# A change to a kernel

A Trainium2 kernel in Tile for eight cores. Each change is traced through the code before it is run; then its result is given, and at the end why.

## The inputs

From the reference program:

~~~python
kernel_name = 'mk_conv_preact_d4_conv_nchw2048_r4_1588b6'
~~~

The reference program's inputs, by name, type and shape, before any split over the cores:

~~~text
x: bfloat16 [4, 512, 16, 32]
L0_conv_gate_w: bfloat16 [8, 512]
L0_conv_w1: bfloat16 [8, 1024, 512]
L0_conv_w2: bfloat16 [8, 512, 1024]
L0_conv_w3: bfloat16 [8, 1024, 512]
L1_conv_w3: bfloat16 [512, 1, 3]
L1_conv_w7: bfloat16 [512, 1, 7]
L1_conv_w15: bfloat16 [512, 1, 15]
L1_conv_w_mix: bfloat16 [32, 96]
L2_conv_w3: bfloat16 [512, 1, 3]
L2_conv_w7: bfloat16 [512, 1, 7]
L2_conv_w15: bfloat16 [512, 1, 15]
L2_conv_w_mix: bfloat16 [32, 96]
L3_conv_w3: bfloat16 [512, 1, 3]
L3_conv_w7: bfloat16 [512, 1, 7]
L3_conv_w15: bfloat16 [512, 1, 15]
L3_conv_w_mix: bfloat16 [32, 96]
~~~

## The kernel

This version passes the check below.

~~~python
import contextlib
import numpy as np
import concourse.bass as bass
from concourse import mybir
from concourse.libnrt import PhysicalAddress, get_dma_mask_from_physical, logical_to_physical_core_id
BF = mybir.dt.bfloat16
F32 = mybir.dt.float32
I32 = mybir.dt.int32
U32 = mybir.dt.uint32
ALU = mybir.AluOpType
ACT = mybir.ActivationFunctionType
AX = mybir.AxisListType
GROUPS = [list(range(8))]
NT = 2048
D = 512
F = 1024
W = 96
TL = 32
CAP = 640
LEAD = 128
HP = LEAD + CAP
TAPS = (3, 7, 15)
JB = (2, 3, 5)
JU = (6, 10, 18)
J4 = (8, 12, 20)
NN = 76
NH = 12
NTOK = 304
NWARM = 4
def input_shard_spec():
    return {}
def _consts():
    p = np.arange(128)
    cb = np.zeros((128, 512), np.float32)
    cb[:, 0:128] = np.eye(128)
    cb[:, 128:256] = (p[:, None] > p[None, :])
    cb[:, 256:384] = 1.0
    cb[:, 384:512] = p[None, :]
    cf = np.zeros((128, 193), np.float32)
    cf[80:, 136] = 1.0
    cf[:, 0:128] = (p[:, None] // 16 == p[None, :] // 16) / 16.0
    cf[:, 128:136] = np.arange(8)[None]
    cf[:, 137:193] = -(np.arange(8)[None, :] > np.arange(7)[:, None]).astype(np.float32).reshape(1, 56)
    return cb, cf
def kernel(tc, ins, outs, dbg=None):
    nc = tc.nc
    V, S, PE, GP, SY = nc.vector, nc.scalar, nc.tensor, nc.gpsimd, nc.sync
    xin = ins["x"][:, :, :, :].rearrange("b t h d -> (b t) (h d)")
    cbn, cfn = _consts()
    import ml_dtypes
    btab = nc.inline_tensor(cbn.astype(ml_dtypes.bfloat16), name="btab")
    ftab = nc.inline_tensor(cfn, name="ftab")
    import ml_dtypes
    hm = np.zeros((8, 128, NN), np.float32)
    hm[0::2, :, 0:NH] = 1e28
    htab = nc.inline_tensor(hm.reshape(8, 128 * NN).astype(ml_dtypes.bfloat16), name="htab")
    with contextlib.ExitStack() as es:
        cp = es.enter_context(tc.sbuf_pool(name="cp", bufs=1))
        wk = es.enter_context(tc.sbuf_pool(name="wk", bufs=2))
        ps = es.enter_context(tc.psum_pool(name="ps", bufs=2))
        pid_s = SY.partition_id()
        pid_v = V.partition_id()
        ET = mybir.EngineType
        es.enter_context(tc.manual_schedule(engines={ET.PE, ET.Activation, ET.DVE, ET.Pool, ET.SP}))
        def evac(eng, out, in_):
            (S.copy if eng == "S" else V.tensor_copy)(out=out, in_=in_)
        x_own = cp.tile([128, 3, D], BF, name="x_own")
        SY.dma_start(x_own[:, 1:3, :], xin[bass.ds(pid_s * 256, 256), :].rearrange("(b p) d -> p b d", p=128))
        perm = cp.tile([128, 128], BF, name="perm")
        cb = cp.tile([128, 512], BF, name="cb")
        S.dma_start(cb[:], btab[:, :])
        cf = cp.tile([128, 193], F32, name="cf")
        S.dma_start(cf[:], ftab[:, :])
        gate = cp.tile([8, D], BF, name="gate")
        SY.dma_start(gate[:], ins["L0_conv_gate_w"][:, :])
        ident, tri, ones, iot = (cb[:, 128 * i:128 * i + 128] for i in range(4))
        gsum = cf[:, 0:128]
        iota8 = cf[:, 128:136]
        junk = cp.tile([128, 512], BF, name="junk")
        V.memset(junk[:], 0.0)
        xc = [cp.tile([128, 2, HP], BF, name=f"xc{z}", tag=("Sel", "xd")[z]) for z in range(2)]
        for z in range(2):
            V.memset(xc[z][:].rearrange("p c n -> p (c n)").bitcast(F32), 0.0)
        mhalf = cp.tile([128, 4], F32, name="mhalf")
        V.memset(mhalf[:], -0.5)
        onesn = cp.tile([128, 128], BF, name="onesn")
        GP.memset(onesn[:], 1.0 / 8192.0)
        epst = cp.tile([128, 1], F32, name="epst")
        GP.memset(epst[:], 1e-5)
        actw = wk.tile([128, 1], F32, name="actw")
        S.activation(out=actw[:], in_=mhalf[:, 0:1], func=ACT.Silu)
        w1r = cp.tile([128, 8, D], BF, name="w1r", tag="rawA")
        w32r = cp.tile([128, 2, 4096], BF, name="w32r", tag="rawBC")
        w3r = w32r[:, 0].rearrange("p (b d) -> p b d", b=8)
        w2r = w32r[:, 1].rearrange("p (b f) -> p b f", b=4)
        for w_, nm in ((w1r[:], "L0_conv_w1"), (w3r, "L0_conv_w3")):
            for h in range(2):
                SY.dma_start(w_[:, 4 * h:4 * h + 4, :], ins[nm][bass.ds(pid_s, 1), 512 * h:512 * h + 512, :].rearrange("o (b p) d -> p (o b) d", p=128))
        SY.dma_start(x_own[:, 0, :], xin[bass.ds((pid_s * 256 + (NT - 128)) % NT, 128), :])
        wmix = cp.tile([32, 3, 96], BF, name="wmix")
        traw = cp.tile([128, 3, 100], BF, name="traw")
        ROFF = (0, 12, 40)
        SOFF = (0, 24, 64)
        for l in range(3):
            SY.dma_start(wmix[:, l, :], ins[f"L{l+1}_conv_w_mix"][:, :])
            for s, k in enumerate(TAPS):
                SY.dma_start(traw[:, l, ROFF[s]:ROFF[s] + 4 * k].rearrange("p (h k) -> p h k", k=k), ins[f"L{l+1}_conv_w{k}"][:, :, :].rearrange("(h p) o k -> p h (o k)", p=128))
        def late_loads():
            SY.dma_start(hold[:], xs[1][0:1, 7, 1, :])
            SY.dma_start(w2r, ins["L0_conv_w2"][bass.ds(pid_s, 1), :, :].rearrange("o (b p) f -> p (o b) f", p=128))
            SY.dma_start(hbig[:], htab[bass.ds(pid_s, 1), :].rearrange("o (p f) -> (o p) f", p=128))
        hold = cp.tile([1, W], BF, name="hold")
        hbig = cp.tile([128, NN], BF, name="hbig")
        xs = [cp.tile([128, 8, 2, W], BF, name=f"xs{z}", tag=f"xs{z}") for z in range(2)]
        xr = [cp.tile([128, 8, 2, W], BF, name=f"xr{z}", tag=f"xr{z}") for z in range(2)]
        cnts = cp.tile([128, 8], BF, name="cnts")
        cnta = cp.tile([128, 8, 8], BF, name="cnta")
        ccx = tc.collective(replica_groups=GROUPS, shared_outs=[xr[0][:], xr[1][:], cnta[:]], sems=3)
        cc = ccx.__enter__()
        RP = cp.tile([128, 4, 3, 136], BF, name="RP")
        GP.memset(RP[:], 0.0)
        Ts = {}
        TAGS = {(1, 0): "w3T", (1, 1): "w2T", (2, 0): "xs0", (2, 1): "w1T", (2, 2): "rawBC"}
        def t_alloc(l, s, eng=GP):
            T = Ts[l, s] = cp.tile([128, 16, J4[s], 32], BF, name=f"T{l}{s}", tag=TAGS.get((l, s), f"T{l}{s}"))
            eng.memset(T[:, :, 0:2, :], 0.0)
        wup = ps.tile([128, 512], F32, name="wup", tag="Y")
        def warm(n, w=512):
            for _ in range(n):
                PE.matmul(wup[:, 0:w], lhsT=junk[:, 0:128], rhs=junk[:, 0:w], start=True, stop=True)
        for a in range(4):
            V.tensor_copy(out=perm[:, 32 * a:32 * a + 32], in_=cb[:, 32 * (3 - a):32 * (3 - a) + 32])
        warm(8)
        t_alloc(0, 2)
        gT = cp.tile([128, 4, 8], BF, name="gT")
        sg = cp.tile([128, 8], F32, name="sg")
        mrn = cp.tile([128, 3, 3], F32, name="mrn")
        Mk = cp.tile([128, 3, 8], BF, name="Mk")
        Wg = cp.tile([128, 3, 8], F32, name="Wg")
        def gating(bs, first):
            n = len(bs)
            sl_ = slice(bs[0], bs[0] + n)
            def t(name, shape, dt=F32):
                return wk.tile([128, n] + shape, dt, name=f"{name}{n}", bufs=1)
            xtp = ps.tile([128, 8, 128], BF, name="xtp", tag="Y")
            for i, b in enumerate(bs):
                for c in range(4):
                    PE.transpose(xtp[:, i * 4 + c, :], x_own[:, b, 128 * c:128 * c + 128], ident)
            xT = wk.tile([128, 8, 128], BF, name="xT", bufs=1)
            me = t("me", [2])
            if first:
                gtp = ps.tile([128, 4, 8], BF, name="gtp", tag="sm")
                for c in range(4):
                    PE.transpose(gtp[:, c, :], gate[:, 128 * c:128 * c + 128], ident[0:8, 0:8])
                scr = wk.tile([128, D], BF, name="scr", bufs=1)
                S.activation(out=scr[:], in_=x_own[:, 2, :], func=ACT.Copy, scale=1.0 / D, accum_out=me[:, 1, 0:1])
                S.activation(out=scr[:], in_=x_own[:, 2, :], func=ACT.Square, scale=D ** -0.5, accum_out=me[:, 1, 1:2])
            for i in range(n):
                S.copy(out=xT[:, 4 * i:4 * i + 4, :], in_=xtp[:, 4 * i:4 * i + 4, :])
            st6 = t("st6", [6])
            mv = t("mv", [2])
            V.bn_stats(out=st6[:, 0, :], in_=x_own[:, bs[0], :])
            V.bn_aggr(out=mv[:, 0, :], in_=st6[:, 0, :])
            V.tensor_copy(out=me[:, 0:1, 0], in_=mv[:, 0:1, 0])
            V.tensor_tensor(out=me[:, 0:1, 1], in0=mv[:, 0:1, 0], in1=mv[:, 0:1, 0], op=ALU.mult)
            V.tensor_tensor(out=me[:, 0:1, 1], in0=me[:, 0:1, 1], in1=mv[:, 0:1, 1], op=ALU.add)
            if first:
                V.tensor_copy(out=gT[:], in_=gtp[:])
            yield
            gps = ps.tile([128, 2 * n], F32, name="gps", tag="sm")
            PE.matmul(gps[:], lhsT=gsum, rhs=me[:].rearrange("p b k -> p (b k)"), start=True, stop=True)
            gm = t("gm", [2])
            V.tensor_copy(out=gm[:].rearrange("p b k -> p (b k)"), in_=gps[:])
            var = t("var", [])
            V.tensor_tensor(out=var[:], in0=gm[:, :, 0], in1=gm[:, :, 0], op=ALU.mult)
            V.tensor_scalar(out=mrn[:, sl_, 0], in0=gm[:, :, 0], scalar1=-1.0, scalar2=None, op0=ALU.mult)
            V.scalar_tensor_tensor(out=var[:], in0=gm[:, :, 1], scalar=1e-5, in1=var[:], op0=ALU.add, op1=ALU.subtract)
            GP.tensor_tensor(out=mrn[:, sl_, 1], in0=var[:], in1=mhalf[:, 0:n], op=ALU.pow)
            if not first:
                yield
            else:
                GP.tensor_tensor(out=mrn[:, sl_, 2], in0=mrn[:, sl_, 0], in1=mrn[:, sl_, 1], op=ALU.mult)
                sgp = ps.tile([128, 8], F32, name="sgp", tag="sm")
                for c in range(4):
                    PE.matmul(sgp[:], lhsT=ones, rhs=gT[:, c, :], start=(c == 0), stop=(c == 3))
                V.tensor_copy(out=sg[:], in_=sgp[:])
                wpiece(w1r, w1T, 0, 0, "S")
            lg = ps.tile([128, 3, 8], F32, name="lg", tag="sm")
            for i in range(n):
                for c in range(4):
                    PE.matmul(lg[:, i, :], lhsT=xT[:, i * 4 + c, :], rhs=gT[:, c, :], start=(c == 0), stop=(c == 3))
            m8 = t("m8", [8])
            ix = t("ix", [8], U32)
            lc = t("lc", [8])
            for i, b in enumerate(bs):
                V.scalar_tensor_tensor(out=lc[:, i, :], in0=sg[:], scalar=mrn[:, b, 0:1], in1=lg[:, i, :], op0=ALU.mult, op1=ALU.add)
            for i, b in enumerate(bs):
                V.max(out=m8[:, i, :], in_=lc[:, i, :])
            for i, b in enumerate(bs):
                V.max_index(out=ix[:, i, :], in_max=m8[:, i, :], in_values=lc[:, i, :])
            yield
            tk = t("tk", [2, 8])
            V.tensor_tensor(out=tk[:], in0=iota8.unsqueeze(1).unsqueeze(1).broadcast_to([128, n, 2, 8]), in1=ix[:, :, 0:2].unsqueeze(3).broadcast_to([128, n, 2, 8]), op=ALU.is_equal)
            V.tensor_tensor(out=Mk[:, sl_, :], in0=tk[:, :, 0, :], in1=tk[:, :, 1, :], op=ALU.add)
            yield
            if not first:
                V.tensor_tensor(out=mrn[:, sl_, 2], in0=mrn[:, sl_, 0], in1=mrn[:, sl_, 1], op=ALU.mult)
            yield
            dd = t("dd", [])
            V.tensor_tensor(out=dd[:], in0=m8[:, :, 0], in1=m8[:, :, 1], op=ALU.subtract)
            V.tensor_tensor(out=dd[:], in0=dd[:], in1=mrn[:, sl_, 1], op=ALU.mult)
            th = t("th", [])
            S.activation(out=th[:], in_=dd[:], func=ACT.Tanh, scale=0.5)
            yield
            gw = t("gw", [2])
            for k in range(2):
                V.tensor_scalar(out=gw[:, :, k], in0=th[:], scalar1=0.5 - k, scalar2=0.5, op0=ALU.mult, op1=ALU.add)
            V.tensor_tensor(out=tk[:], in0=tk[:], in1=gw[:].unsqueeze(3).broadcast_to([128, n, 2, 8]), op=ALU.mult)
            V.tensor_tensor(out=Wg[:, sl_, :], in0=tk[:, :, 0, :], in1=tk[:, :, 1, :], op=ALU.add)
            yield
        w1T = cp.tile([128, 4, F], BF, name="w1T", tag="w1T")
        w3T = cp.tile([128, 4, F], BF, name="w3T", tag="w3T")
        w2T = cp.tile([128, 8, D], BF, name="w2T", tag="w2T")
        def wpiece(wr, wT, h, c2, eng):
            tp = ps.tile([128, 2, 512], BF, name="tpw", tag="A", bufs=4)
            for c in range(2):
                for j in range(4):
                    PE.transpose(tp[:, c, 128 * j:128 * j + 128], wr[:, 4 * h + j, 128 * (2 * c2 + c):128 * (2 * c2 + c) + 128], ident)
            evac(eng, wT[:, 2 * c2:2 * c2 + 2, 512 * h:512 * h + 512], tp[:])
        def w2piece(i, eng):
            tp = ps.tile([128, 1024], BF, name="tpw2", tag="Y")
            for f in range(2):
                for db in range(4):
                    PE.transpose(tp[:, 512 * f + 128 * db:512 * f + 128 * db + 128], w2r[:, db, 128 * (2 * i + f):128 * (2 * i + f) + 128], ident)
            evac(eng, w2T[:, 2 * i:2 * i + 2, :].rearrange("p f d -> p (f d)"), tp[:])
        G0 = gating([1, 2], True)
        next(G0)
        next(G0)
        xn0 = cp.tile([128, 2, D], BF, name="xn0")
        for b in range(2):
            GP.tensor_scalar(out=xn0[:, b, :], in0=x_own[:, 1 + b, :], scalar1=mrn[:, 1 + b, 1:2], scalar2=mrn[:, 1 + b, 2:3], op0=ALU.mult, op1=ALU.add)
        wpiece(w1r, w1T, 0, 1, "S")
        wpiece(w1r, w1T, 1, 0, "S")
        next(G0)
        SC = ps.tile([128, 3, 8], F32, name="SC", tag="sm")
        PE.matmul(SC[:, 1:3, :], lhsT=tri, rhs=Mk[:, 1:3, :], start=True, stop=False, skip_group_check=True)
        PE.matmul(SC[:, 1, :], lhsT=ones, rhs=Mk[:, 2, :], start=False, stop=True, skip_group_check=True)
        cntp = ps.tile([128, 8], F32, name="cntp", tag="sm")
        for b in (1, 2):
            PE.matmul(cntp[:], lhsT=ones, rhs=Mk[:, b, :], start=(b == 1), stop=(b == 2))
        S.copy(out=cnts[:], in_=cntp[:])
        inc_c = cc.remote_dma_broadcast_einops(cnta[:], cnts[:], remote_sem=cc.sems[2], repeat="R p f -> S p R f")
        wpiece(w1r, w1T, 1, 1, "S")
        sla = wk.tile([128, 2, 8], F32, name="sla", bufs=1)
        V.tensor_scalar(out=sla[:], in0=Mk[:, 1:3, :], scalar1=1000.0, scalar2=float(W - 1 - 1000), op0=ALU.mult, op1=ALU.add)
        next(G0)
        sl2 = wk.tile([128, 16, 2], BF, name="sl2", bufs=1)
        V.tensor_tensor(out=sl2[:], in0=sla[:].rearrange("p b e -> p (b e)").unsqueeze(2).broadcast_to([128, 16, 2]), in1=SC[:, 1:3, :].rearrange("p b e -> p (b e)").unsqueeze(2).broadcast_to([128, 16, 2]), op=ALU.subtract)
        P = cp.tile([128, 2, 8, W], BF, name="P", tag="P")
        for b in range(2):
            V.tensor_tensor(out=P[:, b].rearrange("p e (x y) -> p e x y", y=2),
                            in0=iot[:, 0:W].rearrange("p (x y) -> p x y", y=2).unsqueeze(1).broadcast_to([128, 8, W // 2, 2]),
                            in1=sl2[:, 8 * b:8 * b + 8, :].unsqueeze(2).broadcast_to([128, 8, W // 2, 2]), op=ALU.is_equal)
        if True:
            incs = []
            for z in range(2):
                dps = [ps.tile([128, 4 * W], F32, name="dp", tag="Y") for _ in range(2)] + [ps.tile([128, 4 * W], F32, name="dpa", tag="A", bufs=4) for _ in range(2)]
                for b in range(2):
                    for ci in range(2):
                        c = 2 * z + ci
                        for eh in range(2):
                            PE.matmul(dps[2 * ci + eh][:], lhsT=xn0[:, b, 128 * c:128 * c + 128], rhs=P[:, b, 4 * eh:4 * eh + 4, :].rearrange("p e w -> p (e w)"), start=(b == 0), stop=(b == 1))
                for ci in range(2):
                    for eh in range(2):
                        evac("SV"[eh], xs[z][:, 4 * eh:4 * eh + 4, ci, :], dps[2 * ci + eh][:].rearrange("p (e w) -> p e w", w=W))
                incs.append(cc.remote_dma_broadcast_einops(xr[z][:].rearrange("p s c w -> p s (c w)"), xs[z][:].rearrange("p s c w -> p s (c w)"), remote_sem=cc.sems[z], rearrange="R P S F -> S P R F"))
            cc.wait_inc(cc.sems[2], inc_c, acquire=[cnta[:]])
            for z in range(2):
                cc.wait_inc(cc.sems[z], incs[z], acquire=[xr[z][:]])
        ccx.__exit__(None, None, None)
        sfx = wk.tile([128, 7, 8], F32, name="sfx", bufs=1)
        V.scalar_tensor_tensor(out=sfx[:], in0=cnta[:, :, bass.ds(pid_v, 1)].rearrange("p s o -> p o s").broadcast_to([128, 7, 8]), scalar=float(W),
                               in1=cf[:, 137:193].rearrange("p (d s) -> p d s", d=7), op0=ALU.min, op1=ALU.mult)
        sfr = wk.tile([128, 7], F32, name="sfr", bufs=1)
        V.tensor_reduce(out=sfr[:], in_=sfx[:], axis=AX.X, op=ALU.add)
        qi = cp.tile([128, 7], I32, name="qi")
        V.tensor_scalar(out=qi[:], in0=sfr[:], scalar1=float(HP - 128), scalar2=0.0, op0=ALU.add, op1=ALU.max)
        late_loads()
        for b in range(4):
            for s, K in enumerate(TAPS):
                GP.tensor_copy(out=RP[:, b, :, SOFF[s]:SOFF[s] + 4 * JU[s]].rearrange("p l (h u) -> p l h u", u=JU[s])[:, :, :, b:b + K],
                               in_=traw[:, :, ROFF[s]:ROFF[s] + 4 * K].rearrange("p l (h k) -> p l h k", k=K))
        for h in range(2):
            for c2 in range(2):
                wpiece(w3r, w3T, h, c2, "SV"[c2])
        _, qv = nc.values_load_multi_w_load_instructions(qi[0:1, :], engines=(ET.DVE, ET.PE), min_val=0, max_val=HP - 128, skip_runtime_bounds_check_because="qi is clamped at 0 and is HP - 128 less a sum of counts")
        for z in range(2):
            for d in range(7, -1, -1):
                V.tensor_copy(out=xc[z][:, :, 32:HP][:, :, bass.ds(qv[d], W)] if d < 7 else xc[z][:, :, HP - W:HP], in_=xr[z][:, d])
        G1 = gating([0], False)
        next(G1)
        wsel = cp.tile([128, 4, 408, 2], BF, name="wsel")
        def taps(h4):
            tp = ps.tile([128, 512], F32, name="tapp", tag="Y")
            for b in range(4):
                PE.matmul(tp[32 * b:32 * b + 32, 0:408], lhsT=ident[:, 32 * h4:32 * h4 + 32], rhs=RP[:, b].rearrange("p l n -> p (l n)"), start=True, stop=True, skip_group_check=True)
            S.copy(out=wsel[:, h4], in_=tp[:, 0:408].unsqueeze(2).broadcast_to([128, 408, 2]))
        wmT = cp.tile([128, 3, 3, 32], BF, name="wmT")
        mp = ps.tile([128, 9, 32], F32, name="mp", tag="sm")
        for i in range(9):
            for b in range(4):
                PE.matmul(mp[32 * b:32 * b + 32, i, :], lhsT=wmix[:, i // 3, 32 * (i % 3):32 * (i % 3) + 32], rhs=ident[0:32, 0:32], start=(i == 0), stop=(i == 8), skip_group_check=True)
        S.copy(out=wmT[:].rearrange("p l i c -> p (l i) c"), in_=mp[:])
        rel = cp.tile([128, 3, 8], F32, name="rel")
        late = cp.tile([128, 3, 8], BF, name="late")
        lred = cp.tile([128, 1], F32, name="lred")
        full = cp.tile([128, 1], I32, name="full")
        yr2 = cp.tile([128, 4096], BF, name="yr2", tag="rawA")
        ys2 = cp.tile([128, 4096], BF, name="ys2", tag="w1T")
        YC = ((0, 256), (256, 128), (384, 128))
        ZC = ((0, 0), (0, 1), (1, 0), (2, 0))
        yr, ys = ([t_[:, 8 * c0:8 * (c0 + cw)].rearrange("p (e c) -> p e c", e=8) for c0, cw in YC] for t_ in (yr2, ys2))
        Sel = cp.tile([128, 8, 4, NN], BF, name="Sel", tag="Sel")
        sTb = {1: cp.tile([128, 8, 128], BF, name="sT1", tag="P"), 2: cp.tile([128, 8, 128], BF, name="sT2", tag="xs1"), 0: cp.tile([128, 8, 128], BF, name="sT0")}
        def sel_build(b, e4):
            for e in range(e4 * 4, e4 * 4 + 4):
                V.tensor_scalar(out=sTb[b][:, e, :], in0=iot, scalar1=rel[:, b, e:e + 1], scalar2=Wg[:, b, e:e + 1], op0=ALU.is_equal, op1=ALU.mult)
        def sel_piece(b, e4, eng):
            tp = ps.tile([128, 4, 128], BF, name="tp", tag="A", bufs=4)
            for k in range(4):
                PE.transpose(tp[:, k, :], sTb[b][:, e4 * 4 + k, :], ident)
            n0, n1, t0 = (0, NH, 80) if b == 0 else (NH + 32 * (b - 1), NH + 32 * b, 0)
            evac(eng, Sel[:, e4 * 4:e4 * 4 + 4, :, n0:n1], tp[:, :, t0:].rearrange("p e (n a) -> p e a n", a=4))
        t_alloc(0, 1)
        t_alloc(0, 0)
        t_alloc(1, 2)
        cch = tc.collective(replica_groups=GROUPS, shared_outs=[yr2[:]], sems=3)
        ccy = cch.__enter__()
        def t_chunks(l, eng, s, hs=range(16)):
            if (l, s) not in Ts:
                t_alloc(l, s, eng)
            T = Ts[l, s]
            for h in hs:
                r = (16 * s + h) % 3
                o0 = l * 136 + SOFF[s] + (h // 4) * JU[s]
                eng.tensor_tensor(out=T[:, h, 2:, :].rearrange("p u (x y) -> p u x y", y=2),
                                  in0=wsel[:, h % 4, o0:o0 + JU[s], :].unsqueeze(2).broadcast_to([128, JU[s], 16, 2]),
                                  in1=wmT[:, l, r, :].rearrange("p (x y) -> p x y", y=2).unsqueeze(1).broadcast_to([128, JU[s], 16, 2]), op=ALU.mult)
                yield 0.05 + 0.0176 * JU[s]
        def all_chunks(lst):
            for l, s in lst:
                yield from t_chunks(l, V, s)
        chunks = all_chunks([(0, 2), (0, 1), (0, 0), (1, 2)])
        def fill(us):
            while us > 0:
                c = next(chunks, None)
                if c is None:
                    return
                us -= c
        hT = cp.tile([128, 8, HP], BF, name="hT", tag="hT")
        HC = CAP // 2
        SB = [(1, 0), (1, 1), (2, 0), (2, 1), (0, 0), (0, 1)]
        def extra(i):
            if i == 2:
                next(G1)
            if i == 3:
                next(G1)
            if i == 4:
                next(G1)
                next(G1)
                V.tensor_scalar(out=Mk[:, 0, :], in0=Mk[:, 0, :], scalar1=cf[:, 136:137], scalar2=None, op0=ALU.mult)
                next(G0)
                next(G1)
            if i == 6:
                PE.matmul(SC[:, 0, :], lhsT=tri, rhs=Mk[:, 0, :], start=True, stop=False, skip_group_check=True)
                for b in (1, 2):
                    PE.matmul(SC[:, 0, :], lhsT=ones, rhs=Mk[:, b, :], start=False, stop=(b == 2), skip_group_check=True)
                V.tensor_scalar(out=rel[:], in0=SC[:], scalar1=-1.0, scalar2=float(TL + W - 1), op0=ALU.mult, op1=ALU.add)
                next(G0)
            if i == 7:
                next(G1)
                V.tensor_scalar(out=late[:, 0, :], in0=rel[:, 0, :], scalar1=0.0, scalar2=None, op0=ALU.is_lt)
                V.tensor_scalar(out=late[:, 1:3, :], in0=rel[:, 1:3, :], scalar1=float(TL), scalar2=None, op0=ALU.is_lt)
                V.tensor_tensor(out=late[:], in0=late[:], in1=Mk[:], op=ALU.mult)
            if i == 8:
                lsum = ps.tile([128, 24], F32, name="lsum", tag="sm")
                PE.matmul(lsum[:], lhsT=ones, rhs=late[:].rearrange("p b e -> p (b e)"), start=True, stop=True)
                tot = wk.tile([128, 8], F32, name="tot", bufs=1)
                V.tensor_reduce(out=tot[:], in_=cnta[:].rearrange("p s e -> p e s"), axis=AX.X, op=ALU.add)
                lall = wk.tile([128, 32], F32, name="lall", bufs=1)
                V.tensor_scalar(out=lall[:, 24:32], in0=tot[:], scalar1=float(CAP), scalar2=None, op0=ALU.is_gt)
                V.tensor_copy(out=lall[:, 0:24], in_=lsum[:])
                V.tensor_reduce(out=lred[:], in_=lall[:], axis=AX.X, op=ALU.add)
                V.tensor_copy(out=full[:], in_=lred[:])
            if i < 4:
                taps(i)
            if 4 <= i < 8:
                w2piece(i - 4, "SV"[i % 2])
            if 8 <= i < 14:
                sel_build(*SB[i - 8])
            if i == 4:
                list(t_chunks(2, GP, 0))
            if i == 8:
                list(t_chunks(2, GP, 2))
            if i in (5, 6, 7):
                fill(0.3)
            if i >= 13:
                fill(0.7)
        for f in range(8):
            for hh in range(2):
                pp = [ps.tile([128, HC], F32, name=f"pp{i}", tag="A", bufs=4) for i in range(2)]
                for ch in range(2):
                    for i, wT in enumerate((w1T, w3T)):
                        for c in (2 * ch, 2 * ch + 1):
                            PE.matmul(pp[i][:], lhsT=wT[:, c, 128 * f:128 * f + 128], rhs=xc[ch][:, c % 2, LEAD + HC * hh:LEAD + HC * hh + HC], start=(c == 0), stop=(c == 3))
                sl = wk.tile([128, HC], BF, name="sl", bufs=3)
                S.activation(out=sl[:], in_=pp[0][:], func=ACT.Silu)
                V.tensor_tensor(out=hT[:, f, LEAD + hh * HC:LEAD + hh * HC + HC], in0=sl[:], in1=pp[1][:], op=ALU.mult)
                extra(2 * f + hh)
        if True:
            cc = ccy
            incs = []
            yT = [cp.tile([128, 2, HP], BF, name=f"yT{i}", tag=f"xr{i}") for i in range(2)]
            for i in range(2):
                V.memset(yT[i][:, :, 0:LEAD], 0.0)
            def to_slots(c, engs):
                tp = ps.tile([128, 8, 128], BF, name="tpy", tag="Y")
                for d in range(8):
                    PE.transpose(tp[:, d, :], yT[c // 2][:, c % 2, bass.ds(qv[d], 128) if d < 7 else slice(HP - 128, HP)], ident)
                z, ci = ZC[c]
                n = 8 // len(engs)
                for i, eng in enumerate(engs):
                    evac(eng, ys[z][:, n * i:n * i + n, 128 * ci:128 * ci + 128], tp[:, n * i:n * i + n, :])
            def yexchange(z):
                incs.append(cc.remote_dma_broadcast_einops(yr[z], ys[z], remote_sem=cc.sems[z], rearrange="R P S F -> S P R F"))
            for c in range(4):
                for hh in range(2):
                    yp = ps.tile([128, HC], F32, name="yp", tag="A", bufs=4)
                    for f in range(8):
                        PE.matmul(yp[:], lhsT=w2T[:, f, 128 * c:128 * c + 128], rhs=hT[:, f, LEAD + HC * hh:LEAD + HC * hh + HC], start=(f == 0), stop=(f == 7))
                    evac("S", yT[c // 2][:, c % 2, LEAD + HC * hh:LEAD + HC * hh + HC], yp[:])
                    if hh == 0 and c:
                        to_slots(c - 1, "S" if c < 3 else "SV")
                        if c == 2:
                            t10 = t_chunks(1, GP, 0)
                            for _ in range(2):
                                next(t10)
                        if c > 1:
                            yexchange(c - 2)
                            for _ in range(8 if c == 2 else 3):
                                next(t10)
                    if c == 3 and hh == 0:
                        over = nc.values_load(full[0:1, 0:1], engines=(ET.PE, ET.Activation, ET.DVE, ET.SP, ET.Pool), min_val=0, max_val=1 << 20)
                    if 2 * c + hh < 6:
                        sel_piece(*SB[2 * c + hh], "S")
                    fill(2.1 if c < 3 else 0.4)
            to_slots(3, "S")
            yexchange(2)
            for z in range(3):
                cc.wait_inc(cc.sems[z], incs[z], acquire=[yr[z]])
        cch.__exit__(None, None, None)
        xd = cp.tile([128, 4, 384], BF, name="xd", tag="xd")
        acc = cp.tile([128, 3, D], F32, name="acc", tag="w2T")
        fb = cp.tile([128, 12, 512], BF, name="fb", tag="hT")
        wge = cp.tile([128, 3, 1], F32, name="wge")
        with tc.If(over != 0, preferred_fallthrough_block=False):
            for b in range(3):
                V.tensor_scalar(out=fb[:, 0, :], in0=x_own[:, b, :], scalar1=mrn[:, b, 1:2], scalar2=mrn[:, b, 2:3], op0=ALU.mult, op1=ALU.add)
                tp = ps.tile([128, 4, 128], BF, name="tpd", tag="Y")
                for c in range(4):
                    PE.transpose(tp[:, c, :], fb[:, 0, 128 * c:128 * c + 128], ident)
                S.copy(out=xd[:, :, 128 * b:128 * b + 128], in_=tp[:])
                V.tensor_copy(out=acc[:, b, :], in_=x_own[:, b, :])
            with tc.For_i(0, 8, 1) as e:
                V.tensor_copy(out=wge[:], in_=Wg[:, :, bass.ds(e, 1)])
                with tc.For_i(0, F, 128) as f:
                    raw = fb[:, 0:3, :]
                    wt = fb[:, 6:9, :]
                    SY.dma_start(raw[:, 0, :], ins["L0_conv_w1"][bass.ds(e, 1), bass.ds(f, 128), :].rearrange("o f d -> (o f) d"))
                    SY.dma_start(raw[:, 1, :], ins["L0_conv_w3"][bass.ds(e, 1), bass.ds(f, 128), :].rearrange("o f d -> (o f) d"))
                    SY.dma_start(raw[:, 2, :].rearrange("p (b f) -> p b f", b=4), ins["L0_conv_w2"][bass.ds(e, 1), :, bass.ds(f, 128)].rearrange("o (b p) f -> p (o b) f", p=128))
                    for k in range(3):
                        tp = ps.tile([128, 4, 128], BF, name="tpd", tag="Y")
                        for c in range(4):
                            PE.transpose(tp[:, c, :], raw[:, k, 128 * c:128 * c + 128], ident)
                        evac("SVS"[k], wt[:, k, :], tp[:].rearrange("p c f -> p (c f)"))
                    pp = [ps.tile([128, 384], F32, name=f"ppd{k}", tag="A", bufs=4) for k in range(2)]
                    for k in range(2):
                        for c in range(4):
                            PE.matmul(pp[k][:], lhsT=wt[:, k, 128 * c:128 * c + 128], rhs=xd[:, c, :], start=(c == 0), stop=(c == 3))
                    S.activation(out=fb[:, 9, 0:384], in_=pp[0][:], func=ACT.Silu)
                    V.tensor_tensor(out=fb[:, 10, 0:384], in0=fb[:, 9, 0:384], in1=pp[1][:], op=ALU.mult)
                    for b in range(3):
                        yb = ps.tile([128, 512], F32, name="yb", tag="sm")
                        PE.matmul(yb[:], lhsT=fb[:, 10, 128 * b:128 * b + 128], rhs=wt[:, 2, :], start=True, stop=True)
                        V.scalar_tensor_tensor(out=acc[:, b, :], in0=yb[:], scalar=wge[:, b, :], in1=acc[:, b, :], op0=ALU.mult, op1=ALU.add)
            for b in range(3):
                V.tensor_copy(out=x_own[:, b, :], in_=acc[:, b, :])
            V.memset(Sel[:], 0.0)
        fill(99)
        list(t_chunks(1, V, 1, range(11)))
        list(t10)
        list(t_chunks(1, GP, 1, range(11, 16)))
        S.activation(out=actw[:], in_=epst[:], func=ACT.Sqrt)
        cv5 = cp.tile([128, 4, 16, NN], BF, name="cv5", tag="hT")
        xb = cp.tile([128, 16, NN], BF, name="xb0", tag="P")
        sq = cp.tile([128, 16, NN], BF, name="sq")[:]
        def stat_tiles():
            return [ps.tile([128, NN], F32, name=f"stp{k}", tag=("sm", "Y")[k]) for k in range(2)]
        stp = stat_tiles()
        def square(xb, h0, h1, n0):
            S.activation(out=sq[:, h0:h1, n0:], in_=xb[:, h0:h1, n0:], func=ACT.Square)
        def stats(stp, xb, heads, n0, first, last):
            for k, src in ((0, xb), (1, sq)):
                for i, h in enumerate(heads):
                    PE.matmul(stp[k][:, n0:], lhsT=onesn[:], rhs=src[:, h, n0:], start=(first and k == 0 and i == 0), stop=(last and i == len(heads) - 1), skip_group_check=True)
        def halo_stats(stp, n0):
            PE.matmul(stp[1][:, n0:NN], lhsT=ones, rhs=hbig[:, n0:], start=True, stop=False, skip_group_check=True)
        identp = ident.rearrange("p (n a) -> p a n", a=4)
        xnat = cp.tile([128, 4, 4, NN], BF, name="xnat", tag="xr1")
        sqn = sq.rearrange("p (c a) n -> p c a n", a=4)
        cpts = []
        for c in range(4):
            cpt = ps.tile([128, NTOK], F32, name="cpt", tag="A", bufs=4)
            cpts.append(cpt)
            cp3 = cpt[:].rearrange("p (a n) -> p a n", a=4)
            cc_ = slice(128 * c, 128 * c + 128)
            PE.matmul(cp3[:, :, 0:NH], lhsT=x_own[:, 0, cc_], rhs=identp[:, :, 20:32], start=True, stop=False, skip_group_check=True)
            for b in range(2):
                PE.matmul(cp3[:, :, NH + 32 * b:NH + 32 * b + 32], lhsT=x_own[:, 1 + b, cc_], rhs=identp, start=False, stop=False, skip_group_check=True)
        def relayout(c, pieces, c0=None):
            c0 = c if c0 is None else c0
            for i in pieces:
                q, hh = 3 - i // 4, i % 4
                (GP.tensor_copy if c == 3 and i > 11 else S.copy if (c == 2 and i > 11) or (c == 3 and i < 10) else V.tensor_copy)(out=xb[32 * q:32 * q + 32, 4 * c0 + hh:4 * c + 4:4, :], in_=xnat[32 * hh:32 * hh + 32, c0:c + 1, 3 - q, :])
        def nstats(c):
            for k, src in ((0, xnat), (1, sqn)):
                for a in range(4):
                    PE.matmul(stp[k][:], lhsT=onesn[:], rhs=src[:, c, a, :], start=(k == 0 and c == 0 and a == 0), stop=(c == 3 and a == 3), skip_group_check=True)
        halo_stats(stp, 0)
        for c in range(4):
            z, ci = ZC[c]
            for e in range(8):
                PE.matmul(cpts[c][:], lhsT=yr[z][:, e, 128 * ci:128 * ci + 128], rhs=Sel[:, e].rearrange("p a n -> p (a n)"), start=False, stop=(e == 7), skip_group_check=True)
            evac("SVSS"[c], xnat[:, c].rearrange("p a n -> p (a n)"), cpts[c][:])
            S.activation(out=sqn[:, c].rearrange("p a n -> p (a n)"), in_=cpts[c][:], func=ACT.Square)
            if c == 1:
                relayout(1, range(16), 0)
            if c == 2:
                relayout(2, range(16))
            if c > 1:
                nstats(c - 2)
        nstats(2)
        nstats(3)
        relayout(3, (10, 11, 12, 13, 14, 15, 0, 1, 2, 3))
        list(t_chunks(2, GP, 1))
        if dbg is not None:
            SY.dma_start(dbg["x1"][:, :], xb[:].rearrange("p h n -> p (h n)"))
        def warm2():
            wt = ps.tile([128, 512], F32, name="wt", tag="Y")
            for _ in range(NWARM):
                PE.matmul(wt[:], lhsT=ident, rhs=cb[:], start=True, stop=True)
        warm2()
        for l in range(3):
            n0 = 4 * l
            nw = NN - n0
            ng = 19 - l
            red = wk.tile([128, 2, 19], F32, name="red")
            for k in range(2):
                V.tensor_reduce(out=red[:, k, l:], in_=stp[k][:, n0:].rearrange("p (g f) -> p g f", f=4), axis=AX.X, op=ALU.add)
            m2 = wk.tile([128, 19], F32, name="m2")
            S.activation(out=m2[:, l:], in_=red[:, 0, l:], func=ACT.Square)
            vv = wk.tile([128, 19], F32, name="vv")
            V.scalar_tensor_tensor(out=vv[:, l:], in0=red[:, 1, l:], scalar=1e-5, in1=m2[:, l:], op0=ALU.add, op1=ALU.subtract)
            rn = wk.tile([128, 19], F32, name="rn")
            re = wk.tile([128, 2, 19, 4], BF, name="re")
            S.copy(out=re[:, 1, l:, :], in_=red[:, 0, l:].unsqueeze(2).broadcast_to([128, ng, 4]))
            V.reciprocal(out=rn[:, l:], in_=vv[:, l:])
            if l == 0:
                relayout(3, range(4, 7))
            S.activation(out=re[:, 0, l:, :], in_=rn[:, l:].unsqueeze(2).broadcast_to([128, ng, 4]), func=ACT.Sqrt)
            if l == 0:
                relayout(3, range(7, 10))
            ref = re[:].rearrange("p k g f -> p k (g f)")
            xn = cv5[:, 2 + l % 2]
            def center(g):
                hs = slice(4 * g, 4 * g + 4)
                V.tensor_tensor(out=xn[:, hs, n0:], in0=xb[:, hs, n0:], in1=ref[:, 1, n0:].unsqueeze(1).broadcast_to([128, 4, nw]), op=ALU.subtract)
            def scale(g):
                hs = slice(4 * g, 4 * g + 4)
                V.tensor_tensor(out=xn[:, hs, n0:], in0=xn[:, hs, n0:], in1=ref[:, 0, n0:].unsqueeze(1).broadcast_to([128, 4, nw]), op=ALU.mult)
            GO = ((0, 1, 2, 3), (1, 2, 3, 0), (3, 0, 1, 2))[l]
            center(GO[0])
            scale(GO[0])
            center(GO[1])
            center(GO[2])
            scale(GO[1])
            scale(GO[2])
            center(GO[3])
            scale(GO[3])
            n1 = n0 + 4
            if l < 2:
                xb2 = cv5[:, l]
                stp = stat_tiles()
                halo_stats(stp, n1)
            else:
                xb2 = cp.tile([128, 16, NN], BF, name="xb3", tag="xr0")[:]
                of = outs[0][:, :, :, :].rearrange("b t h d -> (b t) (h d)").rearrange("(s n a) c -> n s a c", s=8, a=4)
                PIECE = ((0, 0, 64), (8, 0, 64))
                fo = [cp.tile([w, 4, 8, 32], BF, name=f"fo{i}", tag=("Sel", "xs1", "xr1")[i]) for i, (h, c, w) in enumerate(PIECE)]
                fin = [cp.tile([PIECE[i][2], 8, 1024], BF, name=f"fin{i}", tag=tag) for i, tag in enumerate(("T01", "w3T"))]
                cco = es.enter_context(tc.collective(replica_groups=GROUPS, shared_outs=[t_[:] for t_ in fin], sems=2))
                def to_tokens(i, h0, nh, c0, w, eng, tag):
                    tp = ps.tile([w, 4, 128], F32, name="tpo", tag=tag)
                    for k in range(nh):
                        PE.matmul(tp[:, k, :], lhsT=xb2[:, h0 + k, NH + c0:NH + c0 + w], rhs=perm[:], start=(k == 0), stop=(k == nh - 1), skip_group_check=True)
                    evac(eng, fo[i][:, :, h0 % 8:h0 % 8 + nh, :], tp[:, 0:nh].rearrange("p h (a d) -> p a h d", a=4))
                def send(i):
                    for arm in tc.SwitchCoreId([ET.Pool], n=256):
                        me = arm.logical % 8
                        phys = [logical_to_physical_core_id(arm.logical - me + r, arm.node_id_4) for r in range(8)]
                        masks = [get_dma_mask_from_physical(p, phys[0]) for p in phys]
                        to = PhysicalAddress.from_phys(phys[0], node_id=arm.node_id_4)
                        if me:
                            cco.remote_dma(fin[i][:, me, :], fo[i][:].rearrange("p a h d -> p (a h d)"), remote_sem=cco.sems[i], pid=to.pnc, routing_id=to.rid, dma_engine_mask=masks[me])
                        else:
                            cco.wait_entry_barrier(synchronizes=[fin[i][:, 1:, :]])
                            cco.wait_inc(cco.sems[i], sum(bin(m).count("1") for m in masks[1:]), acquire=[fin[i][:, 1:, :]])
            def conv(cv, h0, nh, c0, w, res, mid):
                first = True
                for hh in range(nh):
                    if hh == nh // 2:
                        mid()
                    h = h0 + hh
                    o = cv[:, hh, c0:c0 + w]
                    if res:
                        PE.matmul(o, lhsT=ident, rhs=xb[:, h, c0:c0 + w], start=first, stop=False, skip_group_check=True)
                        first = False
                    for i3 in range(3):
                        i_ = 3 * h + i3
                        s, hs = i_ // 16, i_ % 16
                        J = JB[s]
                        Th = Ts[l, s][:, hs, :, :].rearrange("p u d -> p (u d)")
                        for j in range(J):
                            jj = J - 1 - j
                            rhs = xn[:, hs, c0 - j:c0 + w - j]
                            PE.matmul(o, lhsT=Th[:, 128 * jj:128 * jj + 128], rhs=rhs, start=first, stop=(hh == nh - 1 and i3 == 2 and jj == 0), skip_group_check=True)
                            first = False
            def add(cv, h0, nh, c0, w):
                V.tensor_tensor(out=xb2[:, h0:h0 + nh, c0:c0 + w], in0=cv[:, :, c0:c0 + w], in1=xb[:, h0:h0 + nh, c0:c0 + w], op=ALU.add)
            if l == 2:
                SEG = ((0, 4, 4, 0, 64), (0, 0, 4, 0, 64), (1, 12, 4, 0, 64), (1, 8, 2, 0, 64), (1, 10, 2, 0, 64))
                def mid_of(k):
                    def mid():
                        if 1 <= k < 3:
                            to_tokens(*SEG[k - 1], "S", ("Y", "sm")[k % 2])
                            if k == 2:
                                send(0)
                        if k == 4:
                            to_tokens(*SEG[2], "S", "sm")
                    return mid
                for k, (i, h0, nh, c0, w) in enumerate(SEG):
                    cv = ps.tile([128, nh, NN], F32, name="cv", tag="A", bufs=4)
                    conv(cv, h0, nh, NH + c0, w, False, mid_of(k))
                    add(cv, h0, nh, NH + c0, w)
                to_tokens(*SEG[3], "V", "Y")
                to_tokens(*SEG[4], "S", "sm")
                send(1)
                break
            HG = ((12, 4), (8, 4), (4, 4), (2, 2), (0, 2)) if l else ((0, 4), (4, 4), (8, 4), (12, 2), (14, 2))
            pe_res = ((4,), (3, 4))[l]
            for g, (h0, nh) in enumerate(HG):
                cv = ps.tile([128, nh, NN], F32, name="cv", tag="A", bufs=4)
                conv(cv, h0, nh, n1, NN - n1, g in pe_res, lambda: None)
                if g in pe_res:
                    S.copy(out=xb2[:, h0:h0 + nh, n1:], in_=cv[:, :, n1:])
                    S.activation(out=sq[:, h0:h0 + nh, n1:], in_=cv[:, :, n1:], func=ACT.Square)
                else:
                    add(cv, h0, nh, n1, NN - n1)
                    square(xb2, h0, h0 + nh, n1)
                if True:
                    for gps_ in {1: ((0,),), 2: ((1,),), 4: ((2, 3), (4,))}.get(g, ()):
                        stats(stp, xb2, [h for gp in gps_ for h in range(HG[gp][0], sum(HG[gp]))], n1, gps_ == (0,), gps_ == (4,))
            warm2()
            xb = xb2
        def own(eng, i):
            h, c, w = PIECE[i]
            eng.dma_start(of[c:c + w, 0, :, 32 * h:32 * h + 256], fo[i][:].rearrange("p a h d -> p a (h d)"))
        def others(eng, i, a):
            h, c, w = PIECE[i]
            eng.dma_start(of[c:c + w, 1:, a, 32 * h:32 * h + 256], fin[i][:, 1:, 256 * a:256 * a + 256])
        for i in range(2):
            with tc.If(pid_s == 0):
                own(SY, i)
                for a in range(4):
                    others(SY, i, a)
~~~

## The check

Each version is built for the chip and then run in the instruction-level simulator with its race detector on. The run must end, and the outputs must be finite and agree with the reference within bounds. A version can fail by a data race, a semaphore race, a deadlock, NaN or inf, wrong values, a read of memory that it has not written, or a refusal by the build. The simulator fills memory that was never written with NaN and refuses most reads of bytes that still belong to an earlier tile. Tile gives a tile its slot at its first write; tiles of one tag take their slots in the order in which the code first writes them, while other ready work may be reordered; a deadlock over slots is found when the kernel is built.

## Change 1, to the kernel above

~~~diff
--- before.py
+++ after.py
@@ -27,6 +27,7 @@
 NH = 12
 NTOK = 304
 NWARM = 4
+NW1 = 4
 def input_shard_spec():
     return {}
 def _consts():
@@ -124,8 +125,8 @@
         def t_alloc(l, s, eng=GP):
             T = Ts[l, s] = cp.tile([128, 16, J4[s], 32], BF, name=f"T{l}{s}", tag=TAGS.get((l, s), f"T{l}{s}"))
             eng.memset(T[:, :, 0:2, :], 0.0)
-        wup = ps.tile([128, 512], F32, name="wup", tag="Y")
         def warm(n, w=512):
+            wup = ps.tile([128, 512], F32, name="wup", tag="Y")
             for _ in range(n):
                 PE.matmul(wup[:, 0:w], lhsT=junk[:, 0:128], rhs=junk[:, 0:w], start=True, stop=True)
         for a in range(4):
@@ -248,8 +249,8 @@
         cntp = ps.tile([128, 8], F32, name="cntp", tag="sm")
         for b in (1, 2):
             PE.matmul(cntp[:], lhsT=ones, rhs=Mk[:, b, :], start=(b == 1), stop=(b == 2))
-        S.copy(out=cnts[:], in_=cntp[:])
-        inc_c = cc.remote_dma_broadcast_einops(cnta[:], cnts[:], remote_sem=cc.sems[2], repeat="R p f -> S p R f")
+        cnt0 = cp.tile([128, 8], F32, name="cnt0")
+        S.activation(out=cnt0[:], in_=cntp[:], func=ACT.Copy, bias=0.5)
         wpiece(w1r, w1T, 1, 1, "S")
         sla = wk.tile([128, 2, 8], F32, name="sla", bufs=1)
         V.tensor_scalar(out=sla[:], in0=Mk[:, 1:3, :], scalar1=1000.0, scalar2=float(W - 1 - 1000), op0=ALU.mult, op1=ALU.add)
@@ -261,6 +262,8 @@
             V.tensor_tensor(out=P[:, b].rearrange("p e (x y) -> p e x y", y=2),
                             in0=iot[:, 0:W].rearrange("p (x y) -> p x y", y=2).unsqueeze(1).broadcast_to([128, 8, W // 2, 2]),
                             in1=sl2[:, 8 * b:8 * b + 8, :].unsqueeze(2).broadcast_to([128, 8, W // 2, 2]), op=ALU.is_equal)
+        V.tensor_scalar(out=cnts[:], in0=cnt0[:], scalar1=float(1 << 24), scalar2=float(1 << 24), op0=ALU.add, op1=ALU.subtract)
+        inc_c = cc.remote_dma_broadcast_einops(cnta[:], cnts[:], remote_sem=cc.sems[2], repeat="R p f -> S p R f")
         if True:
             incs = []
             for z in range(2):
@@ -297,8 +300,6 @@
         for z in range(2):
             for d in range(7, -1, -1):
                 V.tensor_copy(out=xc[z][:, :, 32:HP][:, :, bass.ds(qv[d], W)] if d < 7 else xc[z][:, :, HP - W:HP], in_=xr[z][:, d])
-        G1 = gating([0], False)
-        next(G1)
         wsel = cp.tile([128, 4, 408, 2], BF, name="wsel")
         def taps(h4):
             tp = ps.tile([128, 512], F32, name="tapp", tag="Y")
@@ -311,6 +312,11 @@
             for b in range(4):
                 PE.matmul(mp[32 * b:32 * b + 32, i, :], lhsT=wmix[:, i // 3, 32 * (i % 3):32 * (i % 3) + 32], rhs=ident[0:32, 0:32], start=(i == 0), stop=(i == 8), skip_group_check=True)
         S.copy(out=wmT[:].rearrange("p l i c -> p (l i) c"), in_=mp[:])
+        warm(NW1)
+        for h4 in range(2):
+            taps(h4)
+        G1 = gating([0], False)
+        next(G1)
         rel = cp.tile([128, 3, 8], F32, name="rel")
         late = cp.tile([128, 3, 8], BF, name="late")
         lred = cp.tile([128, 1], F32, name="lred")
@@ -372,10 +378,9 @@
                 next(G0)
                 next(G1)
             if i == 6:
-                PE.matmul(SC[:, 0, :], lhsT=tri, rhs=Mk[:, 0, :], start=True, stop=False, skip_group_check=True)
-                for b in (1, 2):
-                    PE.matmul(SC[:, 0, :], lhsT=ones, rhs=Mk[:, b, :], start=False, stop=(b == 2), skip_group_check=True)
+                PE.matmul(SC[:, 0, :], lhsT=tri, rhs=Mk[:, 0, :], start=True, stop=True, skip_group_check=True)
                 V.tensor_scalar(out=rel[:], in0=SC[:], scalar1=-1.0, scalar2=float(TL + W - 1), op0=ALU.mult, op1=ALU.add)
+                V.tensor_tensor(out=rel[:, 0, :], in0=rel[:, 0, :], in1=cnts[:], op=ALU.subtract)
                 next(G0)
             if i == 7:
                 next(G1)
@@ -392,20 +397,20 @@
                 V.tensor_copy(out=lall[:, 0:24], in_=lsum[:])
                 V.tensor_reduce(out=lred[:], in_=lall[:], axis=AX.X, op=ALU.add)
                 V.tensor_copy(out=full[:], in_=lred[:])
+            if i < 2:
+                taps(i + 2)
             if i < 4:
-                taps(i)
+                list(t_chunks(2, GP, 0, range(i, 16, 4)))
             if 4 <= i < 8:
-                w2piece(i - 4, "SV"[i % 2])
+                w2piece(i - 4, "S")
             if 8 <= i < 14:
                 sel_build(*SB[i - 8])
             if i == 4:
-                list(t_chunks(2, GP, 0))
-            if i == 8:
                 list(t_chunks(2, GP, 2))
-            if i in (5, 6, 7):
-                fill(0.3)
-            if i >= 13:
-                fill(0.7)
+            if 2 <= i < 8:
+                fill(0.5)
+            if i >= 14:
+                fill(0.8)
         for f in range(8):
             for hh in range(2):
                 pp = [ps.tile([128, HC], F32, name=f"pp{i}", tag="A", bufs=4) for i in range(2)]
@@ -441,19 +446,19 @@
                     evac("S", yT[c // 2][:, c % 2, LEAD + HC * hh:LEAD + HC * hh + HC], yp[:])
                     if hh == 0 and c:
                         to_slots(c - 1, "S" if c < 3 else "SV")
-                        if c == 2:
+                        if c == 1:
                             t10 = t_chunks(1, GP, 0)
-                            for _ in range(2):
+                            for _ in range(4):
                                 next(t10)
                         if c > 1:
                             yexchange(c - 2)
-                            for _ in range(8 if c == 2 else 3):
+                            for _ in range(5 if c == 2 else 3):
                                 next(t10)
                     if c == 3 and hh == 0:
                         over = nc.values_load(full[0:1, 0:1], engines=(ET.PE, ET.Activation, ET.DVE, ET.SP, ET.Pool), min_val=0, max_val=1 << 20)
                     if 2 * c + hh < 6:
                         sel_piece(*SB[2 * c + hh], "S")
-                    fill(2.1 if c < 3 else 0.4)
+                    fill(1.6 if c < 3 else 0.4)
             to_slots(3, "S")
             yexchange(2)
             for z in range(3):
@@ -498,9 +503,10 @@
                 V.tensor_copy(out=x_own[:, b, :], in_=acc[:, b, :])
             V.memset(Sel[:], 0.0)
         fill(99)
-        list(t_chunks(1, V, 1, range(11)))
         list(t10)
-        list(t_chunks(1, GP, 1, range(11, 16)))
+        t11 = t_chunks(1, GP, 1)
+        for _ in range(8):
+            next(t11)
         S.activation(out=actw[:], in_=epst[:], func=ACT.Sqrt)
         cv5 = cp.tile([128, 4, 16, NN], BF, name="cv5", tag="hT")
         xb = cp.tile([128, 16, NN], BF, name="xb0", tag="P")
@@ -553,6 +559,7 @@
         nstats(2)
         nstats(3)
         relayout(3, (10, 11, 12, 13, 14, 15, 0, 1, 2, 3))
+        list(t11)
         list(t_chunks(2, GP, 1))
         if dbg is not None:
             SY.dma_start(dbg["x1"][:, :], xb[:].rearrange("p h n -> p (h n)"))
~~~

### Trace

1. Hunks in order.
- `NW1 = 4` is a new constant. `wup` moves inside `warm`, giving one "Y" PSUM tile per call.
- `cnt0` (cp, [128,8] F32, 32 bytes) takes `cntp` plus 0.5 on ScalarE. After `P`, VectorE makes `cnts` from it with ±2^24, and the sems[2] broadcast moves there.
- `G1` starts after `wmT`, behind `warm(NW1)` and `taps(0)`, `taps(1)`.
- At `i == 6`, two SC matmuls are dropped and `cnts` is subtracted from `rel[:, 0, :]`.
- `taps(2)` and `taps(3)` go to i = 0, 1. T20 (tag "xs0") is spread over i = 0..3. T22 (tag "rawBC") moves from i = 8 to i = 4. `w2piece` evacuates on S only. Fill amounts change.
- `t10` starts at c == 1. T11 (tag "w2T") is built wholly on GpSimd, 8 chunks before the relayout and the rest after it.

2. `warm`. The first call issues 8 matmuls and the later one 4, each with `start=True`, into a tile that nobody reads. Tag "Y" has two slots, and a wup is done once its matmuls complete. The next users are `tapp`, `tapp`, `xtp`, each read by an S.copy soon after. `junk` has its own tag and was memset at the start. Nothing is held.

3. `cnts` arithmetic. For c = 2: 2.5 + 2^24. fp32 spacing above 2^24 is 2, so the result is 2^24+2 and `cnts` is 2. For c = 3: 3.5 rounds to 4. For c = 0: 0.5 rounds to 0. For c = 95: 95.5 rounds to 96. For c = 256: 256. No case is a tie, because the fraction is always half a unit off an integer and never at an odd integer. So an odd count is raised by one. VectorE computes in fp32 (the Trainium skill, VectorE page). Even values up to 256 are exact in bf16. `cnts` is therefore no longer the count. Do all users agree on the padded figure?

4. Users of the padded count. `qi[d]` is 640 less the sum over later cores s > d of min(cnta, 96). 96 is even, so every offset is even and an integer.
- The xc copies run d = 7 down to 0. Take c7 = 3, sent as 4: window 6 ends at HP−4, while window 7's three tokens sit in HP−3..HP−1. Column HP−4 keeps window 7's slot 92, whose source column of P matches no token, so it is zero.
- A zero column gives silu(0)·0 = 0 in hT and 0 in yT. The gap is harmless.
- If c = 95, slot 0 of the window is the zero column, still inside it. If c ≥ 96 there is no gap.

5. The return path. `to_slots` takes 128 columns from `qv[d]`, ending at the end of the core's own segment, so own tokens remain at 127 − SC, as `rel` has for blocks 1 and 2. The previous core's tail ends just left of the padded own segment, so its token is at 127 − SC0 − cpad. The new `rel[:, 0, :]` is 127 − tri·Mk0 − `cnts`: the same number. An unpadded sum would have been off by one for odd counts, so the two hunks belong together.
- `late` compares against the new rel, and `tot` sums the padded counts against CAP. Both err only toward the `over` branch, which recomputes exactly.

6. SC bits. `SC[:, 1:3]` was finished early. At i = 6 `SC[:, 0]` is written by one matmul with start and stop. The first_mm clear touches bits of the bank, not data, and nothing accumulates there afterwards. The V read of all three blocks follows as a tracked dependency.

7. Legality. `S.activation(... func=ACT.Copy, bias=0.5)` reads PSUM and writes fp32 SBUF with an immediate bias; the ScalarE page names immediates for bias. `cnts` as bf16 in1 in a VectorE op with an fp32 in0 starts at partition 0 like in0. `cnts` is written by V before the broadcast and read by V at i = 6. The write and the DMA are Tile-tracked, and the V read only adds a reader. The sems[2] increment and its single wait on `inc_c` remain paired, and all eight cores send it in the same place.

8. T20. At i = 0 heads 0, 4, 8, 12 use `wsel[:, 0]`; at i = 1, `wsel[:, 1]`; both are written before the loop. i = 2 uses `wsel[:, 2]`, written by taps(2) at i = 0; i = 3 uses index 3, written at i = 1. Union of `range(i, 16, 4)`: all 16 heads. `wmT` precedes. The slot "xs0" needs only the xs[0] send finished, whose exchange precedes the loop. Every byte has a writer.

9. T22 at i == 4. The slot "rawBC" has one buffer and holds `w32r`. `w2piece(i - 4, "S")` reads `w2r` at i = 4, 5, 6, 7, so the T22 memset comes in the code before three readers of the old tile. Does this close a cycle? The memset on GpSimd must wait until the i = 7 transposes are done; they come from PE.
- PE before that needs pp slots in "A", freed by S silu and V multiply, and "Y" slots freed by S copies. It also needs Mk0 for the i = 6 matmul, from V.
- V's work at i = 4..7 is fill chunks of (0, 2). T02 was memset by GpSimd far earlier, and 12 chunks at most fall in i = 2..7.
- V's `dd` needs `mrn[:, 0, 1]` from the GpSimd pow. That pow is in the second `next(G1)` at i = 2, ahead of the T22 memset on GpSimd.
- `w2r` itself arrives on the SP queue from `late_loads`.
So no instruction up to i = 7 on PE, S, V or SP depends on GpSimd work behind the memset. GpSimd stalls and then goes on. Only a builder forcing one total order across engines would make this a deadlock; the stated rule lets other ready work run.

10. `t10`. 4 at c = 1, 5 at c = 2, 3 at c = 3, then `list(t10)` takes 4: sixteen, with no early end. Its tag "w3T" was last read in the f = 7 matmuls, before c = 1. T11's "w2T" follows w2T and `acc`; both have their last reads before `fill(99)`. 8 nexts of 16, then `list(t11)` before T21, and before the conv at l = 1.

11. Fills. `fill(99)` drains whatever the smaller amounts leave, so T02, T01, T00 and T12 are whole. G1's number of nexts is unchanged; its `xT` (bufs=1) comes after G0's logits, as G0's third next precedes.

12. Space, per partition. Large cp tags: x_own 3072, small constants about 4128, Sel 4864, xd 3072, rawA 8192, rawBC 20480, xs0 8192, xs1 3072, xr 6144, RP 3264, T02 20480, T01 16384, T00 8192, T12 20480, w1T 12288, w3T 16384, w2T 12288, xn0 2048, P 3072, hT 12288, wsel 6528, sT0 2048, sq 2432, others about 3400. That is about 202800. wk adds about 8200, giving about 211000 against about 212,800. The only growth is 32 bytes for cnt0; no tag's maximum changes. It fits.

13. Weighing. No certain fault remains. The riskiest access is the T22 memset ahead of w2r's last readers. It is closed by `if 4 <= i < 8: w2piece(i - 4, "S")`, whose chain needs nothing later from GpSimd. The next risk is the padded count, closed by the subtraction of the same `cnts` from `rel[:, 0, :]`. The forecast is that the version should pass, with a slot deadlock at build as the main alternative.

Verdict before the run: it passes the check (chance of passing: 73 in 100).

### Result

The version passed the check.

## Why change 1 passed

A near version deadlocked:

~~~text
concourse.bass_interp.DeadlockException: Deadlock detected!
Tile dp_316 (needed by I-320, InstMatmult from kernel.py::275) is waiting for a slot of tag 'Y' of pool 'ps' (bufs=2); all of that tag's slots are held by dp_315, wup_166.
If the tiles on a line above must be live at the same time, raise bufs= for their tag or give some of them another tag.
Core 0, ins I-321, InstMatmult from kernel.py::275 deadlocked waiting for instruction I-320, InstMatmult from kernel.py::275 to start in instruction I-321
Core 0, ins I-322, InstMatmult from kernel.py::275 deadlocked waiting for instruction I-321, InstMatmult from kernel.py::275 to start in instruction I-322
[cut]
~~~

From that version to this one:

~~~diff
--- before.py
+++ after.py
@@ -126,6 +126,6 @@
             T = Ts[l, s] = cp.tile([128, 16, J4[s], 32], BF, name=f"T{l}{s}", tag=TAGS.get((l, s), f"T{l}{s}"))
             eng.memset(T[:, :, 0:2, :], 0.0)
-        wup = ps.tile([128, 512], F32, name="wup", tag="Y")
         def warm(n, w=512):
+            wup = ps.tile([128, 512], F32, name="wup", tag="Y")
             for _ in range(n):
                 PE.matmul(wup[:, 0:w], lhsT=junk[:, 0:128], rhs=junk[:, 0:w], start=True, stop=True)
@@ -250,6 +250,6 @@
         for b in (1, 2):
             PE.matmul(cntp[:], lhsT=ones, rhs=Mk[:, b, :], start=(b == 1), stop=(b == 2))
-        cnt0 = cp.tile([128, 8], BF, name="cnt0")
-        S.copy(out=cnt0[:], in_=cntp[:])
+        cnt0 = cp.tile([128, 8], F32, name="cnt0")
+        S.activation(out=cnt0[:], in_=cntp[:], func=ACT.Copy, bias=0.5)
         wpiece(w1r, w1T, 1, 1, "S")
         sla = wk.tile([128, 2, 8], F32, name="sla", bufs=1)
@@ -263,5 +263,5 @@
                             in0=iot[:, 0:W].rearrange("p (x y) -> p x y", y=2).unsqueeze(1).broadcast_to([128, 8, W // 2, 2]),
                             in1=sl2[:, 8 * b:8 * b + 8, :].unsqueeze(2).broadcast_to([128, 8, W // 2, 2]), op=ALU.is_equal)
-        V.scalar_tensor_tensor(out=cnts[:], in0=cnt0[:], scalar=2.0, in1=cnt0[:], op0=ALU.mod, op1=ALU.add)
+        V.tensor_scalar(out=cnts[:], in0=cnt0[:], scalar1=float(1 << 24), scalar2=float(1 << 24), op0=ALU.add, op1=ALU.subtract)
         inc_c = cc.remote_dma_broadcast_einops(cnta[:], cnts[:], remote_sem=cc.sems[2], repeat="R p f -> S p R f")
         if True:
~~~

The easiest place to break was the second warm-up call, `warm(NW1)`, placed after the `wmT` copy. The passing version keeps it right by allocating `wup = ps.tile([128, 512], F32, name="wup", tag="Y")` inside `warm`, so each call has its own tile and the first call's slot is free after its 8 matmuls.

The near version allocated `wup` once, outside. Its last write then came with `warm(NW1)`, after the dispatch loop, so it held one of the two "Y" slots throughout. That loop opens two `dp` tiles of tag "Y" together: PE writes `dps[0]`, then `dps[1]`, and the `evac` calls follow only after both `b` passes. The message shows this: dp_316, needed by I-320, waits while dp_315 and wup_166 hold both slots. dp_315 is released only after matmuls queued behind I-320, and wup_166 only after a later `warm` call.

The rule is in the message (a tag's slots must cover tiles live together) and in the code. In the kernel before the change the outer `wup` was harmless: `warm(8)` was its only use, and `warm2` has its own `wt`. Tile found the cycle at build, so nothing reaches a chip.

The trace in hindsight. Step 1 has "giving one "Y" PSUM tile per call", and step 2 decided it with "Nothing is held", though step 2 looked only at `tapp` and `xtp` after the second call, not at the two `dp` tiles between the calls. Step 11 is true but loose in "comes after G0's logits, as G0's third next precedes": the `lg` matmuls are issued in the second `next(G0)`; the third builds `Mk`. The conclusion is unaffected. Step 9's "V's work at i = 4..7 is fill chunks of (0, 2)" is incomplete: V also runs the `hT` multiplies, the gating steps and `rel`, and none of these waits for GpSimd work behind the T22 memset. Step 13 ranked the T22 memset as riskiest. The pass settles, for the simulator, that T22 at `i == 4` does not deadlock, that the padded counts give right values, and that SBUF space suffices. Step 9 left some builder behaviour open, and step 12's sum of the space is approximate ("about 211000").

To carry over. When a change adds a second call to a helper that writes a tile allocated outside it, check whether that tile now keeps its slot across code between the calls that needs all of the tag's slots at once.
